# A change to a kernel

A Trainium2 kernel in raw Bass. Each change is traced through the code before it is run; then its result is given, and at the end why.

## The inputs

From the reference program:

~~~python
kernel_name = 'mk_prb_d4_jaxref_r8_68fd24'
~~~

The reference program's inputs, by name, type and shape:

~~~text
L0_attn_x: float32 [1, 1024, 256]
L0_attn_wq: float32 [256, 256]
L0_attn_wk: float32 [256, 256]
L0_attn_wv: float32 [256, 256]
L0_attn_wo: float32 [256, 256]
L0_attn_fq1_w: float32 [16, 16]
L0_attn_fq1_b: float32 [16]
L0_attn_fq2_w: float32 [16, 16]
L0_attn_fq2_b: float32 [16]
L0_attn_fk1_w: float32 [16, 16]
L0_attn_fk1_b: float32 [16]
L0_attn_fk2_w: float32 [16, 16]
L0_attn_fk2_b: float32 [16]
L0_attn_norm_w: float32 [16]
L0_ffn_gate_cp: float32 [2033]
L0_ffn_up_cp: float32 [2033]
L0_ffn_down_cp: float32 [2033]
L1_attn_wq: float32 [256, 2048]
L1_attn_wk: float32 [256, 2048]
L1_attn_wv: float32 [256, 2048]
L1_attn_wo: float32 [2048, 256]
L1_ffn_gate_w: float32 [256, 7]
L1_ffn_expert_bias: float32 [7]
L1_ffn_shared_w1: float32 [1, 256, 256]
L1_ffn_shared_w2: float32 [1, 128, 256]
L1_ffn_routed_w1: float32 [7, 256, 256]
L1_ffn_routed_w2: float32 [7, 128, 256]
L2_attn_Wi: float32 [256, 256]
L2_attn_Wf: float32 [256, 256]
L2_attn_Wg: float32 [256, 256]
L2_attn_Wo: float32 [256, 256]
L2_attn_g_norm_weight: float32 [256]
L2_ffn_weight: float32 [256, 256]
L2_ffn_bias: float32 [256]
L3_attn_W_in: float32 [256, 256]
L3_attn_b_in: float32 [256]
L3_attn_W_gx: float32 [8, 32, 16]
L3_attn_b_gx: float32 [8, 16]
L3_attn_W_ga: float32 [8, 32, 16]
L3_attn_b_ga: float32 [8, 16]
L3_attn_a_real: float32 [128]
L3_attn_a_imag: float32 [128]
L3_attn_W_out: float32 [256, 256]
L3_attn_b_out: float32 [256]
L3_ffn_w_gate_up: float32 [2048, 256]
L3_ffn_w_proj: float32 [256, 1024]
~~~

## The kernel

This version passes the check below. Parts that the changes do not touch are left out, as marked.

~~~python
import numpy as np
from contextlib import ExitStack
import concourse.bass as bass
from concourse import mybir
F32 = mybir.dt.float32
F32R = mybir.dt.float32r
BF16 = mybir.dt.bfloat16
U8 = mybir.dt.uint8
I32 = mybir.dt.int32
ALU = mybir.AluOpType
ACT = mybir.ActivationFunctionType
AX = mybir.AxisListType
P = 128
T, D = 1024, 256
NT = T // P
KD = D // P
BW = 512
NB = T // BW
TPB = BW // P
EPS = 1e-5
H0, DK0 = 16, 16
HG = P // DK0
I0 = 1024
NI = I0 // P
N_CTRL = int(I0 * D / 128.9)
SPB = I0 * D // P
WIN = 5
POW = 4
SPR = WIN * POW
H1, DH = 16, 128
WINDOW = 128
SC1 = float(DH) ** -0.5
ER = 7
E1 = ER + 1
CAP = T // ER
ROUNDS, REST = CAP // 8, CAP % 8
assert ROUNDS % 2 == 0 and REST and ROUNDS // 2 < H1
PAD = -4.0
TAKEN = -2.0
CH = 64
NCH = T // CH
GRP = 64
ROUND = 1.5 * 2.0 ** 23
TWO_PI = float(np.float32(6.2831845))
TINY = 2.0 ** -100
TERN = (2 * I0 * D + D * I0) // P
TG = TERN // GRP
# ... lines 48 to 50 left out
ARENA, ZONE = 22000, 17500
ALL = slice(None)
C_ID, C_CAUSAL, C_BD, C_WIN, C_ONE = 0, 128, 256, 384, 640
C_PAR = 768
C_COS = 770
A_Q, A_K, A_V, A_O = 0, 512, 1024, 1536
A_BD = 2048
A_COL = A_BD + 4 * P
A_END = A_COL + 5
R_LB, R_END = 0, D
B_W, B_LW, B_GW = 0, 4 * KD * D, 4 * KD * D + KD * D
B_GATE = B_GW + KD
B_BIAS = B_GATE + KD * ER
B_END = B_BIAS + 1
D_IN, D_OUT, D_BD, D_COL = 0, KD * D, 2 * KD * D, 2 * KD * D + 2 * KD * 64
D_END = D_COL + 6
def build(nc, dram, out):
    ctx = ExitStack()
    with ctx:
        def sb(name, cols, dt=F32, parts=P):
            return ctx.enter_context(nc.sbuf_tensor(name, [parts, cols], dt))
        def sem(name):
            return ctx.enter_context(nc.semaphore(name))
        x = sb("x", NT * D)[:, :].rearrange("p (t d) -> p t d", t=NT)
        xT = sb("xT", KD * T)[:, :].rearrange("p (k t) -> p k t", k=KD)
        const = sb("const", C_COS)[:, :]
        rows = sb("rows", R_END, parts=1)[:, :]
        lB = sb("lB", B_END)[:, :]
        lD = sb("lD", D_END)[:, :]
# ... lines 80 to 89 left out
        with nc.sbuf_tensor("arena0", [P, ARENA0], F32) as arena0:
            pass
        arena = sb("arena", ARENA)
        zone = sb("zone", ZONE)
        ps = [ctx.enter_context(nc.psum_tensor(f"bank{b}", [P, BW], F32))[:, :] for b in range(8)]
# ... lines 95 to 99 left out
        class Carve:
            def __init__(self, memory, at=0):
                self.memory, self.at = memory, at
            def cols(self, n):
                self.at += n
                assert self.at <= self.memory.shape[1], self.at
                return self.memory[:, self.at - n:self.at]
            def grid(self, a, n):
                return self.cols(a * n).rearrange("p (a n) -> p a n", a=a)
        def parts(pair):
            return [t.bitcast(F32R) for t in pair]
        bank_full = [sem(f"bank{b}_full") for b in range(8)]
        uses, counts, left_by, turn = [0] * 8, {}, [None] * 8, [0]
        class Group:
            pass
        def group(ready, bank=None):
            g, b = Group(), turn[0] % 8 if bank is None else bank
            turn[0] += bank is None
            uses[b] += 1
            counts[ready] = counts.get(ready, 0) + 1
            g.ps, g.full_sem, g.full = ps[b], bank_full[b], (bank_full[b], uses[b])
            g.ready_sem, g.ready, g.free = ready, (ready, counts[ready]), left_by[b]
            left_by[b] = g.ready
            return g
        def groups(ready, *shape):
            if not shape:
                return group(ready)
            return [groups(ready, *shape[1:]) for _ in range(shape[0])]
        def step(ins, done):
            ins.then_inc(done, 1)
            counts[done] = counts.get(done, 0) + 1
            return counts[done]
        x_loaded, const_loaded, spline_loaded, mask_loaded = (
            sem("x_loaded"), sem("const_loaded"), sem("spline_loaded"), sem("mask_loaded"))
        lA_loaded, lB_loaded, lD_loaded, rows_loaded, raw_loaded = (
            sem("lA_loaded"), sem("lB_loaded"), sem("lD_loaded"), sem("rows_loaded"), sem("raw_loaded"))
        dve_done, act_done, pool_done = sem("dve_done"), sem("act_done"), sem("pool_done")
        ln_var, ln_inv, xn_ready, xT_ready, x_added = (
            sem("ln_var"), sem("ln_inv"), sem("xn_ready"), sem("xT_ready"), sem("x_added"))
        spl_x, spl_first, spl_done = sem("spl_x"), sem("spl_first"), sem("spl_done")
        raw0_ready, v0_ready, f2_ready, f1_ready = (
# ... lines 141 to 150 left out
        aff_ready, score_ready, wsel_ready, wcol_ready, topk = (
            sem("aff_ready"), sem("score_ready"), sem("wsel_ready"), sem("wcol_ready"), sem("topk"))
        rope_half, qk_ready, v1_ready, smax_ready, exp_done, rinv_ready, prob_ready, pT_ready, oT1_ready = (
            sem("rope_half"), sem("qk_ready"), sem("v1_ready"), sem("smax_ready"), sem("exp_done"),
            sem("rinv_ready"), sem("prob_ready"), sem("pT_ready"), sem("oT1_ready"))
        w1e_loaded, w2e_loaded = [sem("w1e_loaded0"), sem("w1e_loaded1")], [sem("w2e_loaded0"), sem("w2e_loaded1")]
        esilu_ready, ehid_ready = sem("esilu_ready"), sem("ehid_ready")
# ... lines 158 to 192 left out
        V = [m.cols(SPB) for _ in range(3)]
# ... lines 194 to 212 left out
        def by_group(t):
            return t.rearrange("p (g e) -> p g e", e=GRP)
        def tern_part(n):
            return by_group(w16[:, n * I0:(n + 1) * I0])
        def tern_group(what, n):
            gn = I0 // GRP
            return tern_s[:, what * TG + n * gn:what * TG + (n + 1) * gn].unsqueeze(2).to_broadcast([P, gn, GRP])
        m, z = Carve(arena), Carve(zone)
        xn1 = m.grid(NT, D)
# ... lines 222 to 225 left out
        wv2 = [z.grid(KD, 2 * DH) for _ in range(2)]
        wo2p = [z.cols(D) for _ in range(2)]
        xT1 = [z.grid(KD, T) for _ in range(2)]
        qT1, kT1, v1 = m.cols(T), m.cols(T), m.grid(NT, 2 * DH)
# ... lines 230 to 232 left out
        pT1 = m.cols(NT * 2 * P).rearrange("p (t s q) -> p t s q", t=NT, s=2)
        oT1 = [z.cols(T) for _ in range(2)]
        rsum, rinv, nmax = m.cols(NT), m.cols(NT), m.cols(NT)
        aff, affT = m.grid(NT, ER), m.cols(T)[0:ER, :]
        beats = m.cols(ER * NT * ER).rearrange("p (o t e) -> p o t e", o=ER, t=NT)
# ... lines 238 to 278 left out
        for c in range(NT):
            g_s0.append(groups(st_ready, 4))
            g_gu0.append([(group(silu_ready), group(hid_ready)) for _ in range(NB)])
            g_kv0.append(group(kv_read) if c < NT - 1 else None)
            g_o0.append(group(osq_ready))
        g_down0 = groups(x_added, NT // 2)
        g_oT0 = groups(oT_ready, NB, KD)
        g_wo0 = groups(x_added, NT // 2)
        g_xT[1] = groups(xT_ready, NB, KD)
        g_affT = [group(affT_ready, 3 + b) for b in range(NB)]
        g_aff = group(aff_ready, 5)
        g_sT = [group(topk, 6 + b) for b in range(NB)]
        HEAD0 = dict(uses=list(uses), added=counts[x_added], left=list(left_by))
        PER_HEAD = [0, 0, 2, 2, 2, 2, 3, 3]
        for b in range(8):
            uses[b] += PER_HEAD[b] * H1
        counts[x_added] += 4 * H1
        WSEL = dict(uses=uses[0])
        uses[0] += 1
        EXP0 = dict(uses=list(uses), added=counts[x_added])
        for b in range(8):
            uses[b] += 2 * (E1 // 2)
        counts[x_added] += E1 * 4
        LAST_ADDS = [4 * a + 2 * b + j for b in range(NB) for a in range(2) for j in range(2)]
        left_by = [(x_added, counts[x_added] - 7 + LAST_ADDS.index(b)) for b in range(8)]
        turn[0] = 0
        g_xT[2], g_gate2 = [None] * NB, [[[None] * NB for _ in range(KD)] for _ in range(3)]
# ... lines 306 to 311 left out
        g_bwT = group(bwT_ready)
        g_ffn2 = groups(x_added, NT // 2)
        g_wT3 = groups(wT3_ready, TERN // (8 * P))
        g_ms2 = group(ms2_ready)
        g_wo2 = groups(x_added, NT // 2)
        g_xT[3] = groups(xT_ready, NB, KD)
        g_xh3 = groups(xh_ready, NB, KD)
        g_gate3 = groups(gate3_ready, 2, NB)
        FIRST, SUMS = [(turn[0] + n) % 8 for n in range(4)], [(turn[0] + 4 + n) % 8 for n in range(4)]
        g_gu3 = [[(group(silu_ready, FIRST[2 * b]), group(hid_ready, FIRST[2 * b + 1])) for b in range(NB)] for _ in range(NI)]
        g_out3 = [group(x_added, b) for b in FIRST]
        g_ms3 = group(ms3_ready, FIRST[0])
        g_down3 = [group(x_added, b) for b in SUMS]
        block = ctx.enter_context(nc.Block())
        @block.sync
        def _(sp):
# ... lines 328 to 335 left out
            sp.dma_start(lD, dram["lD"]).then_inc(lD_loaded, 16)
            sp.wait_ge(x_added, HEAD0["added"])
            sp.dma_start(wqk, dram["qk"][0]).then_inc(wqk_loaded, 16)
            sp.dma_start(cosT, dram["cossin"][:, 0:T]).then_inc(cs_loaded, 16)
# ... lines 340 to 345 left out
            def next_weights(h):
                sp.wait_ge(wqk_split, h + 1)
                sp.dma_start(wqk, dram["qk"][h + 1]).then_inc(wqk_loaded, 16)
                sp.wait_ge(wo_split, h + 1)
                sp.dma_start(wo1, dram["wo"][h + 1]).then_inc(wo_loaded, 16)
# ... lines 351 to 371 left out
        def _(pe):
            def reuse(g):
                if g.free:
                    pe.wait_ge(*g.free)
            def turn_xn(layer, xn, b):
                for k in range(KD):
                    g = g_xT[layer][b][k]
                    reuse(g)
                    for tt in range(TPB):
                        t = b * TPB + tt
                        pe.wait_ge(xn_ready, NT * layer + t + 1)
                        last = pe.transpose(g.ps[:, tt * P:(tt + 1) * P], xn[:, t, k * P:(k + 1) * P], ident)
                    last.then_inc(g.full_sem, 1)
            def wide(g, weight, act, b):
                reuse(g)
                for k in range(KD):
                    last = pe.matmul(g.ps, weight(k), act[:, k, b * BW:(b + 1) * BW], start=(k == 0), stop=(k == KD - 1))
                last.then_inc(g.full_sem, 1)
            def tall(g, p, terms):
                reuse(g)
                for tt in range(2):
                    ops = terms(2 * p + tt)
                    for n, (lhs, rhs) in enumerate(ops):
                        last = pe.matmul(g.ps[:, tt * D:(tt + 1) * D], lhs, rhs, start=(n == 0), stop=(n == len(ops) - 1))
                last.then_inc(g.full_sem, 1)
            def tok(t):
                return slice(t * P, (t + 1) * P)
            def split_product(dst, terms, open_end=False):
                for n, ((lhi, llo), (rhi, rlo)) in enumerate(terms):
                    pe.matmul(dst, lhi, rhi, start=(n == 0), stop=False)
                    pe.matmul(dst, lhi, rlo, start=False, stop=False)
                    last = pe.matmul(dst, llo, rhi, start=False, stop=(n == len(terms) - 1 and not open_end))
                return last
            def cut(pair, *at):
                return [t[at] for t in pair]
            pe.wait_ge(spline_loaded, 48)
            for w in range(3):
# ... lines 409 to 443 left out
            for c in range(NT):
# ... lines 445 to 470 left out
                for j in range(4):
                    pe.wait_ge(*g_s0[c][j].ready)
                    for a in range(4):
                        half, par = divmod(a, 2)
                        h = half * HG + 2 * j + par
                        last = pe.matmul(g.ps[:, h * DK0:(h + 1) * DK0], st0[c % 2][:, j, a, :], v0[:, c, h * DK0:(h + 1) * DK0],
                                         start=(c == 0 and j == 0 and a == 0), stop=(j == 3 and a == 3), skip_group_check=True)
                last.then_inc(g.full_sem, 1)
            pe.wait_ge(*g_spl[2][-1][1].ready)
# ... lines 480 to 497 left out
                g = g_affT[b]
                reuse(g)
                for k in range(KD):
                    last = pe.matmul(g.ps[0:ER, :], lB[:, B_GATE + k * ER:B_GATE + (k + 1) * ER], xT[:, k, b * BW:(b + 1) * BW],
                                     start=(k == 0), stop=(k == KD - 1))
                last.then_inc(g.full_sem, 1)
            def project_qk(h, j, pair=None):
                mm, b = 1 - j % 2, j // 2
                if j == 0:
                    pe.wait_ge(wqk_split, h + 1)
                if j < 2 and pair is not None:
                    pe.wait_ge(v1_ready, pair * 4 + (3 + j))
                elif j >= 2 or not isinstance(h, int):
                    pe.wait_ge(rope_half, h * 4 + (j - 1))
                split_product(ps[j % 2], [(cut(parts(wqk2), ALL, tok(mm * KD + k)), cut(parts(xT1), ALL, k, slice(b * BW, (b + 1) * BW)))
                                          for k in range(KD)]).then_inc(qk_full, 1)
            def project_v(pair, p):
                if p == 0:
                    pe.wait_ge(wv_split, pair + 1)
                if p < 2:
                    pe.wait_ge(rope_half, pair * 8 + (3 + p))
                else:
                    pe.wait_ge(v1_ready, pair * 4 + (p - 1))
                for tt in range(2):
                    last = split_product(ps[p % 2][:, tt * D:(tt + 1) * D], [(cut(parts(xT1), ALL, k, tok(2 * p + tt)), cut(parts(wv2), ALL, k))
                                                                             for k in range(KD)])
                last.then_inc(v_full, 1)
            def scores(h, gs):
                for g in gs:
                    pe.wait_ge(qk_ready, h * 4 + (2 if g < 2 else 4))
                    if g >= 2:
                        pe.wait_ge(smax_ready, h * 4 + (g - 1))
                    for tt in range(2):
                        t = 2 * g + tt
                        lo = P if t == 0 else 0
                        last = pe.matmul(ps[2 + g % 2][:, tt * 2 * P + lo:(tt + 1) * 2 * P], qT1[:, tok(t)],
                                         kT1[:, t * P - P + lo:t * P + P], start=True, stop=True)
                    last.then_inc(bank_full[2 + g % 2], 1)
            def turn_probs(h, g):
                pe.wait_ge(exp_done, h * 4 + (g + 1))
                if g >= 2:
                    pe.wait_ge(pT_ready, h * 4 + (g - 1))
                for tt in range(2):
                    for s in range(2):
                        t = 2 * g + tt
                        if t or s:
                            last = pe.transpose(ps[4 + g % 2][:, tok(2 * tt + s)], S1[:, t, tok(s)], ident)
                last.then_inc(bank_full[4 + g % 2], 1)
            def weigh_values(h, pair, c, g):
                mine = slice(c * DH, (c + 1) * DH)
                pe.wait_ge(pT_ready, h * 4 + (g + 1))
                if g % 2 == 0:
                    pe.wait_ge(x_added, h * 4 + (HEAD0["added"] - 1 + g // 2))
                if g == 0:
                    pe.wait_ge(v1_ready, pair * 4 + 4)
                for tt in range(2):
                    t = 2 * g + tt
                    if t:
                        pe.matmul(ps[6 + g // 2][:, tok(t % TPB)], v1[:, t - 1, mine], pT1[:, t, 0, :], start=True, stop=False)
                    last = pe.matmul(ps[6 + g // 2][:, tok(t % TPB)], v1[:, t, mine], pT1[:, t, 1, :], start=(t == 0), stop=True)
                if g % 2:
                    last.then_inc(bank_full[6 + g // 2], 1)
            def project_out(h, p):
                if p == 0:
                    pe.wait_ge(wo_split, h + 1)
                pe.wait_ge(oT1_ready, h * 2 + (p // 2 + 1))
                if p == 1:
                    pe.wait_ge(oT1_ready, h * 2 + 2)
                if p >= 2:
                    pe.wait_ge(x_added, h * 4 + (HEAD0["added"] + p - 1))
                for tt in range(2):
                    last = split_product(ps[6 + p % 2][:, tt * D:(tt + 1) * D], [(cut(parts(oT1), ALL, tok(2 * p + tt)), parts(wo2p))])
                last.then_inc(bank_full[6 + p % 2], 1)
            def head(pair, c, more=True, more_v=True):
                h, next_pair = pair * 2 + c, None if c else pair
                if more:
                    project_qk(h + 1, 0, next_pair)
                scores(h, [2])
                if more:
                    project_qk(h + 1, 1, next_pair)
                scores(h, [3])
                turn_probs(h, 0)
                turn_probs(h, 1)
                if more:
                    project_qk(h + 1, 2)
                weigh_values(h, pair, c, 0)
                turn_probs(h, 2)
                if more:
                    project_qk(h + 1, 3)
                weigh_values(h, pair, c, 1)
                turn_probs(h, 3)
                weigh_values(h, pair, c, 2)
                weigh_values(h, pair, c, 3)
                if c and more_v:
                    project_v(pair + 1, 0)
                if more:
                    scores(h + 1, [0, 1])
                for p in range(NT // 2):
                    project_out(h, p)
                    if c and more_v and p < NT // 2 - 1:
                        project_v(pair + 1, p + 1)
            pe.wait_ge(*g_xT[1][NB - 1][KD - 1].ready)
            for left in HEAD0["left"][0:2]:
                pe.wait_ge(*left)
            for j in range(4):
# ... lines 603 to 611 left out
            for b in range(NB):
# ... lines 613 to 616 left out
                last.then_inc(g.full_sem, 1)
            for left in HEAD0["left"]:
                pe.wait_ge(*left)
            scores(0, [0, 1])
# ... lines 621 to 625 left out
            pe.wait_ge(wsel_ready, 1)
            pe.wait_ge(x_added, EXP0["added"])
            for t in range(NT):
                last = pe.transpose(ps[0][:, t * ER:(t + 1) * ER], wT1[:, tok(t)], ident[0:ER, 0:ER])
            last.then_inc(bank_full[0], 1)
            pe.wait_ge(wcol_ready, 1)
            with pe.Fori(0, E1 // 2) as i:
                for a in range(2):
                    pe.wait_ge(w1e_split[a], i + 1)
                    for j in range(4):
                        b, n = divmod(j, 2)
                        pe.wait_ge(x_added, i * 8 + (EXP0["added"] + 4 * a + j - 7))
                        split_product(ps[4 * a + j], [(cut(parts(w1e2[a]), ALL, tok(k * KD + n)), cut(parts(xT1), ALL, k, slice(b * BW, (b + 1) * BW)))
                                                      for k in range(KD)]).then_inc(bank_full[4 * a + j], 1)
                for a in range(2):
                    pe.wait_ge(w2e_split[a], i + 1)
                    for j in range(4):
                        pe.wait_ge(ehid_ready, i * 4 + (2 * a + j // 2 + 1))
                        for tt in range(2):
                            last = split_product(ps[4 * a + j][:, tt * D:(tt + 1) * D], [(cut(parts(ehid2), ALL, a, tok(2 * j + tt)), parts(w2e2[a]))])
                        last.then_inc(bank_full[4 * a + j], 1)
            def gate2(n, half, b):
                base = B_W + (1, 0, 2)[n] * KD * D + half * P
                wide(g_gate2[n][half][b], lambda k: lB[:, base + k * D:base + k * D + P], xT, b)
# ... lines 650 to 714 left out
            def hidden_of(q):
                for b in range(NB):
                    for n, g in enumerate(g_gu3[q][b]):
                        reuse(g)
                        for k in range(KD):
                            weight = gu_T[:, k, n * I0 + q * P:n * I0 + (q + 1) * P].bitcast(F32R)
                            for m, part in enumerate(parts(xT3)):
                                last = pe.matmul(g.ps, weight, part[:, k, b * BW:(b + 1) * BW], start=(k == 0 and m == 0), stop=(k == KD - 1 and m == 1))
                        last.then_inc(g.full_sem, 1)
# ... lines 724 to 742 left out
            for k, (part, ready) in enumerate(((hre, hre3_ready), (him, h3_ready))):
                pe.wait_ge(ready, 1)
                for p, g in enumerate(g_out3):
                    if k == 0:
                        reuse(g)
                    for tt in range(2):
                        last = pe.matmul(g.ps[:, tt * D:(tt + 1) * D], part[:, tok(2 * p + tt)], lD[:, D_OUT + k * D:D_OUT + (k + 1) * D],
                                         start=(k == 0 and tt == 0), stop=(k == 1 and tt == 1), skip_group_check=True)
                    if k == 1:
                        last.then_inc(g.full_sem, 1)
# ... lines 753 to 760 left out
        def _(act):
            act.dma_start(const, dram["const"]).then_inc(const_loaded, 16)
            act.dma_start(rows, dram["rows"]).then_inc(rows_loaded, 16)
            def keep_xT(layer, blocks=range(NB)):
                for b in blocks:
                    for k in range(KD):
                        g = g_xT[layer][b][k]
                        act.wait_ge(*g.full)
                        act.activation(xT[:, k, b * BW:(b + 1) * BW], g.ps, ACT.Copy).then_inc(g.ready_sem, 1)
# ... lines 770 to 791 left out
            for mm in range(4):
                for b in range(NB):
# ... lines 794 to 798 left out
                    if mm < KD:
                        act.activation(f2s[:, n % 2, :], g.ps, ACT.Identity, scale=DK0 ** -0.5, bias=small[:, 8:9]).then_inc(g.ready_sem, 1)
                    else:
                        act.activation(f2s[:, n % 2, :], g.ps, ACT.Identity, bias=lA[:, A_COL + 3:A_COL + 4]).then_inc(g.ready_sem, 1)
            for p in range(NT // 2):
# ... lines 804 to 829 left out
                for k in range(KD):
                    g = g_oT0[b][k]
                    act.wait_ge(*g.full)
                    act.activation(oT0[:, k, b * BW:(b + 1) * BW], g.ps, ACT.Copy, scale=lA[:, A_COL + 4:A_COL + 5]).then_inc(g.ready_sem, 1)
            for b in range(NB):
                for k in range(KD):
                    g, at = g_xT[1][b][k], slice(b * BW, (b + 1) * BW)
                    act.wait_ge(*g.full)
                    act.activation(xT1[0][:, k, at].bitcast(F32R), g.ps, ACT.Copy).then_inc(xT_hi, 1)
                    act.activation(xT[:, k, at], g.ps, ACT.Copy).then_inc(xT1_kept, 1)
            def round_wv(pair):
                act.wait_ge(wv_loaded, pair * 16 + 16)
                if not isinstance(pair, int):
                    act.wait_ge(v_full, pair * 4)
                act.activation(wv2[0].bitcast(F32R), wv1.rearrange("p (k c) -> p k c", k=KD), ACT.Copy).then_inc(wv_hi, 1)
            def keep_v(pair):
                for p in range(NT // 2):
                    act.wait_ge(v_full, pair * 4 + (p + 1))
                    act.activation(v1[:, 2 * p:2 * p + 2, :], ps[p % 2].rearrange("p (t d) -> p t d", t=2), ACT.Copy).then_inc(v1_ready, 1)
            def keep_pT(h, g):
                act.wait_ge(bank_full[4 + g % 2], h * 2 + (HEAD0["uses"][4 + g % 2] + g // 2 + 1))
                if g == 0:
                    act.activation(pT1[:, 0, 1, :], ps[4][:, P:2 * P], ACT.Copy)
                    act.activation(pT1[:, 1, :, :], ps[4][:, 2 * P:4 * P].rearrange("p (s q) -> p s q", s=2), ACT.Copy).then_inc(pT_ready, 1)
                else:
                    act.activation(pT1[:, 2 * g:2 * g + 2, :, :], ps[4 + g % 2].rearrange("p (t s q) -> p t s q", t=2, s=2), ACT.Copy).then_inc(pT_ready, 1)
            def keep_oT(h, b):
                act.wait_ge(bank_full[6 + b], h * 3 + (HEAD0["uses"][6 + b] + 1))
                act.activation(oT1[0][:, b * BW:(b + 1) * BW].bitcast(F32R), ps[6 + b], ACT.Copy).then_inc(oT1_hi, 1)
            def keep_raw(h, j):
                act.wait_ge(qk_full, h * 4 + (j + 1))
                if not isinstance(h, int):
                    act.wait_ge(qk_ready, h * 4 + (j - 3))
                act.activation(qraw[:, j, :], ps[j % 2], ACT.Copy).then_inc(raw_kept, 1)
            def round_wqk(h):
                act.wait_ge(wqk_loaded, h * 16 + 16)
                if not isinstance(h, int) or h:
                    act.wait_ge(qk_full, h * 4)
                act.activation(wqk2[0].bitcast(F32R), wqk, ACT.Copy).then_inc(wqk_hi, 1)
            def round_wo(h):
                act.wait_ge(wo_loaded, h * 16 + 16)
                act.wait_ge(bank_full[7], h * 3 + HEAD0["uses"][7])
                act.activation(wo2p[0].bitcast(F32R), wo1, ACT.Copy).then_inc(wo_hi, 1)
            def head(pair, c, more=True, more_v=True):
                h = pair * 2 + c
                for g in range(4):
                    act.wait_ge(smax_ready, h * 4 + (g + 1))
                    for t in (2 * g, 2 * g + 1):
                        lo = P if t == 0 else 0
                        last = act.activation(S1[:, t, lo:], S1[:, t, lo:], ACT.Exp, scale=-1.0, bias=nmax[:, t:t + 1], accum_out=rsum[:, t:t + 1])
                    last.then_inc(exp_done, 1)
                    if more and g >= 2:
                        keep_raw(h + 1, g - 2)
                keep_pT(h, 0)
                keep_pT(h, 1)
                round_wo(h)
                if more_v and not c:
                    round_wv(pair + 1)
                if more:
                    keep_raw(h + 1, 2)
                keep_pT(h, 2)
                if more:
                    keep_raw(h + 1, 3)
                keep_oT(h, 0)
                keep_pT(h, 3)
                keep_oT(h, 1)
                if more_v:
                    round_wqk(h + 2)
                    if c:
                        keep_v(pair + 1)
# ... lines 900 to 904 left out
            for j in range(4):
                keep_raw(0, j)
            round_wqk(1)
            keep_v(0)
# ... lines 909 to 913 left out
            with act.Fori(0, E1 // 2) as i:
                for a in range(2):
                    act.wait_ge(w1e_loaded[a], i * 16 + 16)
                    act.wait_ge(bank_full[4 * a + 3], i * 2 + EXP0["uses"][4 * a + 3])
                    act.activation(w1e2[a][0].bitcast(F32R), w1e[a], ACT.Copy).then_inc(w1e_hi[a], 1)
                for a in range(2):
                    act.wait_ge(w2e_loaded[a], i * 16 + 16)
                    act.activation(w2e2[a][0].bitcast(F32R), w2e[a], ACT.Copy).then_inc(w2e_hi[a], 1)
                for a in range(2):
                    for b in range(NB):
                        act.wait_ge(bank_full[4 * a + 2 * b + 1], i * 2 + (EXP0["uses"][4 * a + 2 * b + 1] + 1))
                        act.activation(esilu[:, a, b * BW:(b + 1) * BW], ps[4 * a + 2 * b + 1], ACT.Silu).then_inc(esilu_ready, 1)
                    for b in range(NB):
# ... lines 927 to 944 left out
            for n, g in enumerate(g_wT3):
                act.wait_ge(*g.full)
                ps16 = g.ps.bitcast(BF16)
                if n < 4:
                    act.activation(gu_T[:, :, n * BW:(n + 1) * BW].bitcast(F32R), ps16.rearrange("p (k r) -> p k r", k=KD), ACT.Copy).then_inc(g.ready_sem, 1)
                else:
                    act.activation(pr_T[:, :, (n - 4) * P:(n - 3) * P].bitcast(F32R), ps16.rearrange("p (q d) -> p q d", q=NI), ACT.Copy).then_inc(g.ready_sem, 1)
            act.wait_ge(*g_ms2.ready)
# ... lines 953 to 971 left out
            def silu_of(q):
                for b in range(NB):
                    n = q * NB + b
                    g = g_gu3[q][b][0]
                    act.wait_ge(*g.full)
                    if n >= 2:
                        act.wait_ge(hid_ready, NI * NB + n - 1)
                    act.activation(silu3[:, n % 2, :], g.ps, ACT.Silu).then_inc(g.ready_sem, 1)
            def keep_hidden(q):
                for b in range(NB):
                    n = q * NB + b
                    act.wait_ge(*g_gu3[q][b][1].ready)
                    if n >= 2:
                        act.wait_ge(hsq_ready, n)
                    act.activation(hsq3[:, n % 2, :], hid3[:, n % 4, :], ACT.Square)
                    if q >= 3:
                        act.wait_ge(hid3_used, q - 2)
                    act.activation(hid3p[0][:, q % 3, b * BW:(b + 1) * BW].bitcast(F32R), hid3[:, n % 4, :], ACT.Copy).then_inc(hid3_hi, 1)
# ... lines 990 to 1025 left out
        def _(dve):
            def chain(ins):
                dve.wait_ge(dve_done, step(ins, dve_done))
            def after(k):
                dve.wait_ge(dve_done, k)
            def measure(tiles):
                for t in tiles:
                    step(dve.bn_stats(stats[:, t, :], x[:, t, :]), dve_done)
            def normalise(layer, xn, b):
                after(counts[dve_done])
                for t in range(b * TPB, (b + 1) * TPB):
                    k = step(dve.bn_aggr(mv[:, t, :], stats[:, t, :]), dve_done)
                after(k)
                inv = slice(b * TPB, (b + 1) * TPB)
                dve.tensor_scalar(lnw[:, inv], mv[:, inv, 1], EPS, None, ALU.add).then_inc(ln_var, 1)
                dve.wait_ge(ln_inv, NB * layer + b + 2)
                for t in range(b * TPB, (b + 1) * TPB):
                    dve.tensor_scalar(xn[:, t, :], x[:, t, :], mv[:, t, 0:1], lnw[:, t:t + 1], ALU.subtract, ALU.mult).then_inc(xn_ready, 1)
            def add_pair(g, p):
                dve.wait_ge(*g.full)
                dve.tensor_tensor(x[:, 2 * p:2 * p + 2, :], x[:, 2 * p:2 * p + 2, :],
                                  g.ps.rearrange("p (t d) -> p t d", t=2), ALU.add).then_inc(g.ready_sem, 1)
            def x_is(value):
                dve.wait_ge(x_added, value)
            dve.wait_ge(spline_loaded, 48)
            for c in range(SPB // BW):
                at = slice(c * BW, (c + 1) * BW)
                dve.tensor_tensor(win[0:3 * SPR, at], win[0:3 * SPR, at], phase[0:3 * SPR, at], ALU.mult).then_inc(spl_x, 1)
            def second_cubics(w):
                for c in range(SPB // BW):
                    g = g_spl[w][c][1]
                    dve.wait_ge(*g.full)
                    dve.wait_ge(*g_spl[w][c][0].ready)
                    dve.copy_predicated(V[w][:, c * BW:(c + 1) * BW], smask[:, w // 2, c * BW:(c + 1) * BW], g.ps).then_inc(g.ready_sem, 1)
# ... lines 1060 to 1100 left out
            def sums_of_squares(c):
                dve.wait_ge(*g_o0[c].ready)
                dve.tensor_reduce(oss[:, 0, c * H0:(c + 1) * H0], osq[:, c % 2, :].rearrange("p (h e) -> p h e", e=DK0),
                                  AX.X, ALU.add).then_inc(oms_ready, 1)
# ... lines 1105 to 1160 left out
            def hold():
                dve.sem_inc(held, 1)
            def take_eight(r):
                dve.wait_ge(topk, r * 2 + NB)
                hold()
                dve.max(top8, sT[:, 0:T]).then_inc(topk, 1)
                dve.wait_ge(topk, r * 2 + (NB + 1))
                hold()
                dve.match_replace(sT[:, 0:T], top8, sT[:, 0:T], TAKEN).then_inc(topk, 1)
            def rotate(h, j):
                dst_b = j // 2
                at = slice(dst_b * BW, (dst_b + 1) * BW)
                dve.wait_ge(raw_kept, h * 4 + (j + 1))
                if not isinstance(h, int):
                    dve.wait_ge(qk_ready, h * 4 + (j - 3))
                dve.tensor_tensor(qsin[0:64, j, :], ps[j % 2][64:128, :], sinT[64:128, at], ALU.mult)
                dve.tensor_tensor(qsin[64:128, j, :], ps[j % 2][0:64, :], sinT[0:64, at], ALU.mult).then_inc(rope_half, 1)
            def row_max(h, g):
                dve.wait_ge(bank_full[2 + g % 2], h * 2 + (HEAD0["uses"][2 + g % 2] + g // 2 + 1))
                hold()
                for tt in range(2):
                    t = 2 * g + tt
                    lo = P if t == 0 else 0
                    last = dve.tensor_tensor_reduce(S1[:, t, lo:], ps[2 + g % 2][:, tt * 2 * P + lo:(tt + 1) * 2 * P], winmask[:, lo:],
                                                    -SC1, 3.0e38, ALU.add, ALU.min, nmax[:, t:t + 1])
                last.then_inc(smax_ready, 1)
            def rest_of_oT(h, b):
                dve.wait_ge(oT1_hi, h * 2 + (b + 1))
                at = slice(b * BW, (b + 1) * BW)
                dve.tensor_tensor(oT1[1][:, at].bitcast(F32R), ps[6 + b], oT1[0][:, at], ALU.subtract).then_inc(oT1_ready, 1)
            def add_head(h, p):
                dve.wait_ge(bank_full[6 + p % 2], h * 3 + (HEAD0["uses"][6 + p % 2] + 2 + p // 2))
                dve.wait_ge(x_added, h * 4 + (HEAD0["added"] + p - 3))
                for tt in range(2):
                    t = 2 * p + tt
                    last = dve.scalar_tensor_tensor(out=x[:, t, :], in0=ps[6 + p % 2][:, tt * D:(tt + 1) * D], scalar=rinv[:, t:t + 1],
                                                    in1=x[:, t, :], op0=ALU.mult, op1=ALU.add)
                last.then_inc(x_added, 1)
            def weigh_tokens():
                dve.wait_ge(topk, NB + 2 * ROUNDS)
                chain(dve.max(top8, sT[:, 0:T]))
                chain(dve.memset(top8[:, REST:], PAD))
                step(dve.match_replace(sT, top8, sT, TAKEN), dve_done)
                chain(dve.tensor_scalar(sT0, sT0, 0.0, None, ALU.max))
                dve.scalar_tensor_tensor(out=wT1, in0=sT[:, 0:T], scalar=TAKEN, in1=sT0, op0=ALU.is_equal, op1=ALU.mult).then_inc(wsel_ready, 1)
            def head(h, more, choose):
                for g in range(4):
                    row_max(h, g)
                if not more:
                    weigh_tokens()
                if more:
                    rotate(h + 1, 0)
                    rotate(h + 1, 1)
                if choose:
                    take_eight(h * 2)
                if more:
                    rotate(h + 1, 2)
                    rotate(h + 1, 3)
                dve.wait_ge(exp_done, h * 4 + 4)
                dve.reciprocal(rinv, rsum).then_inc(rinv_ready, 1)
                for b in range(NB):
                    rest_of_oT(h, b)
                if choose:
                    take_eight(h * 2 + 1)
                dve.wait_ge(rinv_ready, h + 1)
                for p in range(4):
                    add_head(h, p)
            dve.wait_ge(cs_loaded, 32)
            for j in range(4):
                rotate(0, j)
            dve.memset(beats, 0.0).then_inc(beats_clear, 1)
            dve.wait_ge(*g_aff.full)
# ... lines 1233 to 1258 left out
            chain(dve.memset(wcol, 1.0))
            dve.wait_ge(bank_full[0], WSEL["uses"] + 1)
            dve.tensor_copy(wcol[:, 0:ER, :], ps[0][:, 0:NT * ER].rearrange("p (t e) -> p e t", t=NT)).then_inc(wcol_ready, 1)
            dve.wait_ge(wcol_ready, 1)
            def hidden_pair(i):
                for a in range(2):
                    for b in range(NB):
                        dve.wait_ge(bank_full[4 * a + 2 * b], i * 2 + (EXP0["uses"][4 * a + 2 * b] + 1))
                        dve.wait_ge(esilu_ready, i * 4 + (2 * a + b + 1))
                        dve.tensor_tensor(ehid[:, a, b * BW:(b + 1) * BW], ps[4 * a + 2 * b], esilu[:, a, b * BW:(b + 1) * BW], ALU.mult).then_inc(eprod_ready, 1)
                    for b in range(NB):
                        at = slice(b * BW, (b + 1) * BW)
                        dve.wait_ge(ehid_hi, i * 4 + (2 * a + b + 1))
                        dve.tensor_tensor(ehid2[1][:, a, at].bitcast(F32R), ehid[:, a, at], ehid2[0][:, a, at], ALU.subtract).then_inc(ehid_ready, 1)
            def add_expert(i, a, j, before):
                dve.wait_ge(bank_full[4 * a + j], i * 2 + (EXP0["uses"][4 * a + j] + 2))
                dve.wait_ge(x_added, before)
                for tt in range(2):
                    t = 2 * j + tt
                    last = dve.scalar_tensor_tensor(out=x[:, t, :], in0=ps[4 * a + j][:, tt * D:(tt + 1) * D], scalar=wcol[:, i * 2 + a, t:t + 1],
                                                    in1=x[:, t, :], op0=ALU.mult, op1=ALU.add)
                last.then_inc(x_added, 1)
            with dve.Fori(0, E1 // 2 - 1) as i:
                hidden_pair(i)
                for a in range(2):
                    for j in range(4):
                        add_expert(i, a, j, i * 8 + (EXP0["added"] + 4 * a + j - 3))
            hidden_pair(E1 // 2 - 1)
            for n, bank in enumerate(LAST_ADDS):
                a, j = divmod(bank, 4)
                add_expert(E1 // 2 - 1, a, j, EXP0["added"] + 4 * E1 - 8 + (n - 1 if a else 0))
                if a:
                    x_is(EXP0["added"] + 4 * E1 - 7 + n)
                    measure((2 * j, 2 * j + 1))
                if n % 4 == 3:
# ... lines 1294 to 1319 left out
            def add_scaled(g, p, scale):
                dve.wait_ge(*g.full)
                for tt in range(2):
                    t = 2 * p + tt
                    last = dve.scalar_tensor_tensor(out=x[:, t, :], in0=g.ps[:, tt * D:(tt + 1) * D], scalar=scale[:, t:t + 1], in1=x[:, t, :],
                                                    op0=ALU.mult, op1=ALU.add)
                last.then_inc(g.ready_sem, 1)
            def rest_of_xT3(b):
                for k in range(KD):
                    g, at = g_xT[3][b][k], slice(b * BW, (b + 1) * BW)
                    dve.wait_ge(xT_hi, NB * KD + KD * b + k + 1)
                    dve.tensor_tensor(xT3[1][:, k, at].bitcast(F32R), g.ps, xT3[0][:, k, at], ALU.subtract).then_inc(g.ready_sem, 1)
# ... lines 1332 to 1340 left out
            def rest_of_hidden(q):
                for b in range(NB):
                    n = q * NB + b
                    at = slice(b * BW, (b + 1) * BW)
                    dve.wait_ge(hid3_hi, n + 1)
                    dve.tensor_tensor(hid3p[1][:, q % 3, at].bitcast(F32R), hid3[:, n % 4, :], hid3p[0][:, q % 3, at], ALU.subtract).then_inc(hid3_split, 1)
            def hidden(q):
                for b in range(NB):
                    n = q * NB + b
                    g1, g = g_gu3[q][b]
                    dve.wait_ge(*g.full)
                    dve.wait_ge(*g1.ready)
                    if n >= 4:
                        dve.wait_ge(hid3_split, n - 3)
                    dve.tensor_tensor(hid3[:, n % 4, :], g.ps, silu3[:, n % 2, :], ALU.mult).then_inc(g.ready_sem, 1)
                if q:
                    rest_of_hidden(q - 1)
            def whole(dst, src):
                return dve.tensor_scalar(dst, src, ROUND, ROUND, ALU.add, ALU.subtract)
            rest_of_xT3(1)
            xr, xi, gx, ga, mag, msq, tau, theta = c3[0:8]
# ... lines 1362 to 1437 left out
        def _(pool):
            def chain(ins):
                pool.wait_ge(pool_done, step(ins, pool_done))
            def inverse_deviations(layer):
                for b in range(NB):
                    pool.wait_ge(ln_var, NB * layer + b + 1)
                    pool.tensor_tensor(lnw[:, b * TPB:(b + 1) * TPB], lnw[:, b * TPB:(b + 1) * TPB], minus_half, ALU.pow).then_inc(ln_inv, 1)
# ... lines 1445 to 1452 left out
                chain(pool.tensor_tensor(t0, t0, w, ALU.subtract))
                pool.tensor_tensor(w, w, t0, ALU.add).then_inc(tern_ready, 1)
                pool.wait_ge(tern_ready, n + 1)
            def rest(pair, whole):
                return pool.tensor_tensor(pair[1].bitcast(F32R), whole, pair[0], ALU.subtract)
            def turn_qk(h, js):
                for j in js:
                    at = slice((j // 2) * BW, (j // 2 + 1) * BW)
                    pool.wait_ge(raw_kept, h * 4 + (j + 1))
                    pool.tensor_tensor(qraw[:, j, :], qraw[:, j, :], cosT[:, at], ALU.mult).then_inc(cos_done, 1)
                    pool.wait_ge(cos_done, h * 4 + (j + 1))
                    pool.wait_ge(rope_half, h * 4 + (j + 1))
                    pool.tensor_tensor((kT1, qT1)[j % 2][:, at], qraw[:, j, :], qsin[:, j, :], ALU.add).then_inc(qk_ready, 1)
            def rest_of_wqk(h):
                pool.wait_ge(wqk_hi, h + 1)
                rest(wqk2, wqk).then_inc(wqk_split, 1)
            def rest_of_wv(pair):
                pool.wait_ge(wv_hi, pair + 1)
                rest(wv2, wv1.rearrange("p (k c) -> p k c", k=KD)).then_inc(wv_split, 1)
            def rest_of_wo(h):
                pool.wait_ge(wo_hi, h + 1)
                rest(wo2p, wo1).then_inc(wo_split, 1)
            inverse_deviations(1)
            pool.wait_ge(cs_loaded, 32)
            rest_of_wqk(0)
# ... lines 1478 to 1480 left out
            def beside_head(h):
                turn_qk(h + 1, (0, 1))
                rest_of_wo(h)
                turn_qk(h + 1, (2, 3))
# ... lines 1485 to 1525 left out
def halves(w):
    k, n = w.shape
    return w.reshape(k // P, P, n).transpose(1, 0, 2).reshape(P, -1)
def spline_plan():
    n = I0 * D
    t = np.linspace(0.0, N_CTRL - 1.0, n, dtype=np.float64)
    seg = np.clip(np.floor(t).astype(np.int64), 0, N_CTRL - 2).reshape(SPB, P)
    first = seg[:, 0]
    past = (seg - first[:, None]).T
    assert past.min() == 0 and past.max() == 1
    points = np.clip(first[None, :] - 1 + np.arange(WIN)[:, None], 0, N_CTRL - 1)
    phi = t.reshape(SPB, P)[:, 0] - first
    delta = (N_CTRL - 1.0) / (n - 1)
    cubic = 0.5 * np.array([[0, -1, 2, -1], [2, 0, -5, 3], [0, 1, 4, -3], [0, 0, -1, 1]], np.float64)
    choose = [[1, 0, 0, 0], [1, 1, 0, 0], [1, 2, 1, 0], [1, 3, 3, 1]]
    basis = np.zeros((3 * SPR, 3, 2, P))
    for s in range(2):
        z = np.arange(P) * delta - s
        for k in range(4):
            for c in range(POW):
                row = sum(cubic[k, n_] * choose[n_][c] * z ** (n_ - c) for n_ in range(c, POW))
                for w in range(3):
                    basis[w * SPR + (k + s) * POW + c, w, s] = row
    return points, phi, past, basis
def kernel(**inputs):
    import concourse.bacc as bacc
# ... lines 1552 to 1558 left out
    for name, order in (("gate", order_gu), ("up", order_gu), ("down", order_dn)):
        cp = a[f"L0_ffn_{name}_cp"]
        win.append(np.repeat(cp[points[:, order]], POW, axis=0))
        phase.append(np.tile(phi[order][None] ** np.arange(POW)[:, None], (WIN, 1)))
# ... lines 1563 to 1575 left out
    cossin = np.concatenate([np.tile(np.cos(freq), (2, 1)), np.concatenate([np.sin(freq), -np.sin(freq)], 0)], 1).astype(f32)
    rst = np.tile((np.arange(T) % CH != 0).astype(f32), (P, 1))
# ... lines 1578 to 1583 left out
    lA += [np.tile(a[f"L0_attn_{c}"], HG)[:, None] for c in ("fq1_b", "fq2_b", "fk1_b", "fk2_b", "norm_w")]
# ... lines 1585 to 1592 left out
    bias3 = np.tile(a["L3_attn_b_out"], (P, 1))
# ... lines 1594 to 1616 left out
    dram = {k[3:]: nc.dram_tensor(k, v.shape, mybir.dt.from_np(v.dtype), kind="ExternalInput").ap()
            for k, v in arrays.items()}
    out = nc.dram_tensor("out", (NT, P, D), F32, kind="ExternalOutput").ap()
# ... lines 1620 to 1623 left out
~~~

## The check

Each version is built for the chip and then run in the instruction-level simulator with its race detector on. The run must end, and the outputs must be finite and agree with the reference within bounds. A version can fail by a data race, a semaphore race, a deadlock, NaN or inf, wrong values, a read of memory that it has not written, or a refusal by the build. The simulator fills memory that was never written with NaN and refuses most reads of bytes that still belong to an earlier tile.

## Change 1, to the kernel above

~~~diff
--- before.py
+++ after.py
@@ -125,6 +125,8 @@
             if not shape:
                 return group(ready)
             return [groups(ready, *shape[1:]) for _ in range(shape[0])]
+        def first(n):
+            return isinstance(n, int) and n == 0
         def step(ins, done):
             ins.then_inc(done, 1)
             counts[done] = counts.get(done, 0) + 1
@@ -289,7 +291,8 @@
         g_aff = group(aff_ready, 5)
         g_sT = [group(topk, 6 + b) for b in range(NB)]
         HEAD0 = dict(uses=list(uses), added=counts[x_added], left=list(left_by))
-        PER_HEAD = [0, 0, 2, 2, 2, 2, 3, 3]
+        PER_HEAD = [0, 0, 2, 2, 3, 3, 2, 2]
+        OUT1 = [6, 7, 4, 5]
         for b in range(8):
             uses[b] += PER_HEAD[b] * H1
         counts[x_added] += 4 * H1
@@ -507,7 +510,7 @@
                     pe.wait_ge(wqk_split, h + 1)
                 if j < 2 and pair is not None:
                     pe.wait_ge(v1_ready, pair * 4 + (3 + j))
-                elif j >= 2 or not isinstance(h, int):
+                elif j >= 2 or not first(h):
                     pe.wait_ge(rope_half, h * 4 + (j - 1))
                 split_product(ps[j % 2], [(cut(parts(wqk2), ALL, tok(mm * KD + k)), cut(parts(xT1), ALL, k, slice(b * BW, (b + 1) * BW)))
                                           for k in range(KD)]).then_inc(qk_full, 1)
@@ -535,7 +538,9 @@
                     last.then_inc(bank_full[2 + g % 2], 1)
             def turn_probs(h, g):
                 pe.wait_ge(exp_done, h * 4 + (g + 1))
-                if g >= 2:
+                if g < 2:
+                    pe.wait_ge(x_added, h * 4 + (HEAD0["added"] - 1 + g))
+                else:
                     pe.wait_ge(pT_ready, h * 4 + (g - 1))
                 for tt in range(2):
                     for s in range(2):
@@ -547,7 +552,7 @@
                 mine = slice(c * DH, (c + 1) * DH)
                 pe.wait_ge(pT_ready, h * 4 + (g + 1))
                 if g % 2 == 0:
-                    pe.wait_ge(x_added, h * 4 + (HEAD0["added"] - 1 + g // 2))
+                    pe.wait_ge(x_added, h * 4 + (HEAD0["added"] - 3 + g // 2))
                 if g == 0:
                     pe.wait_ge(v1_ready, pair * 4 + 4)
                 for tt in range(2):
@@ -560,14 +565,14 @@
             def project_out(h, p):
                 if p == 0:
                     pe.wait_ge(wo_split, h + 1)
-                pe.wait_ge(oT1_ready, h * 2 + (p // 2 + 1))
-                if p == 1:
+                if p < 2:
+                    pe.wait_ge(oT1_ready, h * 2 + (p + 1))
+                if p == 2:
                     pe.wait_ge(oT1_ready, h * 2 + 2)
-                if p >= 2:
-                    pe.wait_ge(x_added, h * 4 + (HEAD0["added"] + p - 1))
+                bank = OUT1[p]
                 for tt in range(2):
-                    last = split_product(ps[6 + p % 2][:, tt * D:(tt + 1) * D], [(cut(parts(oT1), ALL, tok(2 * p + tt)), parts(wo2p))])
-                last.then_inc(bank_full[6 + p % 2], 1)
+                    last = split_product(ps[bank][:, tt * D:(tt + 1) * D], [(cut(parts(oT1), ALL, tok(2 * p + tt)), parts(wo2p))])
+                last.then_inc(bank_full[bank], 1)
             def head(pair, c, more=True, more_v=True):
                 h, next_pair = pair * 2 + c, None if c else pair
                 if more:
@@ -839,7 +844,7 @@
                     act.activation(xT[:, k, at], g.ps, ACT.Copy).then_inc(xT1_kept, 1)
             def round_wv(pair):
                 act.wait_ge(wv_loaded, pair * 16 + 16)
-                if not isinstance(pair, int):
+                if not first(pair):
                     act.wait_ge(v_full, pair * 4)
                 act.activation(wv2[0].bitcast(F32R), wv1.rearrange("p (k c) -> p k c", k=KD), ACT.Copy).then_inc(wv_hi, 1)
             def keep_v(pair):
@@ -847,28 +852,28 @@
                     act.wait_ge(v_full, pair * 4 + (p + 1))
                     act.activation(v1[:, 2 * p:2 * p + 2, :], ps[p % 2].rearrange("p (t d) -> p t d", t=2), ACT.Copy).then_inc(v1_ready, 1)
             def keep_pT(h, g):
-                act.wait_ge(bank_full[4 + g % 2], h * 2 + (HEAD0["uses"][4 + g % 2] + g // 2 + 1))
+                act.wait_ge(bank_full[4 + g % 2], h * 3 + (HEAD0["uses"][4 + g % 2] + g // 2 + 1))
                 if g == 0:
                     act.activation(pT1[:, 0, 1, :], ps[4][:, P:2 * P], ACT.Copy)
                     act.activation(pT1[:, 1, :, :], ps[4][:, 2 * P:4 * P].rearrange("p (s q) -> p s q", s=2), ACT.Copy).then_inc(pT_ready, 1)
                 else:
                     act.activation(pT1[:, 2 * g:2 * g + 2, :, :], ps[4 + g % 2].rearrange("p (t s q) -> p t s q", t=2, s=2), ACT.Copy).then_inc(pT_ready, 1)
             def keep_oT(h, b):
-                act.wait_ge(bank_full[6 + b], h * 3 + (HEAD0["uses"][6 + b] + 1))
+                act.wait_ge(bank_full[6 + b], h * 2 + (HEAD0["uses"][6 + b] + 1))
                 act.activation(oT1[0][:, b * BW:(b + 1) * BW].bitcast(F32R), ps[6 + b], ACT.Copy).then_inc(oT1_hi, 1)
             def keep_raw(h, j):
                 act.wait_ge(qk_full, h * 4 + (j + 1))
-                if not isinstance(h, int):
+                if not first(h):
                     act.wait_ge(qk_ready, h * 4 + (j - 3))
                 act.activation(qraw[:, j, :], ps[j % 2], ACT.Copy).then_inc(raw_kept, 1)
             def round_wqk(h):
                 act.wait_ge(wqk_loaded, h * 16 + 16)
-                if not isinstance(h, int) or h:
+                if not first(h):
                     act.wait_ge(qk_full, h * 4)
                 act.activation(wqk2[0].bitcast(F32R), wqk, ACT.Copy).then_inc(wqk_hi, 1)
             def round_wo(h):
                 act.wait_ge(wo_loaded, h * 16 + 16)
-                act.wait_ge(bank_full[7], h * 3 + HEAD0["uses"][7])
+                act.wait_ge(bank_full[5], h * 3 + HEAD0["uses"][5])
                 act.activation(wo2p[0].bitcast(F32R), wo1, ACT.Copy).then_inc(wo_hi, 1)
             def head(pair, c, more=True, more_v=True):
                 h = pair * 2 + c
@@ -878,8 +883,8 @@
                         lo = P if t == 0 else 0
                         last = act.activation(S1[:, t, lo:], S1[:, t, lo:], ACT.Exp, scale=-1.0, bias=nmax[:, t:t + 1], accum_out=rsum[:, t:t + 1])
                     last.then_inc(exp_done, 1)
-                    if more and g >= 2:
-                        keep_raw(h + 1, g - 2)
+                    if more and g in (1, 2):
+                        keep_raw(h + 1, g - 1)
                 keep_pT(h, 0)
                 keep_pT(h, 1)
                 round_wo(h)
@@ -1171,7 +1176,7 @@
                 dst_b = j // 2
                 at = slice(dst_b * BW, (dst_b + 1) * BW)
                 dve.wait_ge(raw_kept, h * 4 + (j + 1))
-                if not isinstance(h, int):
+                if not first(h):
                     dve.wait_ge(qk_ready, h * 4 + (j - 3))
                 dve.tensor_tensor(qsin[0:64, j, :], ps[j % 2][64:128, :], sinT[64:128, at], ALU.mult)
                 dve.tensor_tensor(qsin[64:128, j, :], ps[j % 2][0:64, :], sinT[0:64, at], ALU.mult).then_inc(rope_half, 1)
@@ -1189,11 +1194,12 @@
                 at = slice(b * BW, (b + 1) * BW)
                 dve.tensor_tensor(oT1[1][:, at].bitcast(F32R), ps[6 + b], oT1[0][:, at], ALU.subtract).then_inc(oT1_ready, 1)
             def add_head(h, p):
-                dve.wait_ge(bank_full[6 + p % 2], h * 3 + (HEAD0["uses"][6 + p % 2] + 2 + p // 2))
+                bank = OUT1[p]
+                dve.wait_ge(bank_full[bank], h * PER_HEAD[bank] + (HEAD0["uses"][bank] + PER_HEAD[bank]))
                 dve.wait_ge(x_added, h * 4 + (HEAD0["added"] + p - 3))
                 for tt in range(2):
                     t = 2 * p + tt
-                    last = dve.scalar_tensor_tensor(out=x[:, t, :], in0=ps[6 + p % 2][:, tt * D:(tt + 1) * D], scalar=rinv[:, t:t + 1],
+                    last = dve.scalar_tensor_tensor(out=x[:, t, :], in0=ps[bank][:, tt * D:(tt + 1) * D], scalar=rinv[:, t:t + 1],
                                                     in1=x[:, t, :], op0=ALU.mult, op1=ALU.add)
                 last.then_inc(x_added, 1)
             def weigh_tokens():
@@ -1206,11 +1212,10 @@
             def head(h, more, choose):
                 for g in range(4):
                     row_max(h, g)
+                    if more and g in (1, 2):
+                        rotate(h + 1, g - 1)
                 if not more:
                     weigh_tokens()
-                if more:
-                    rotate(h + 1, 0)
-                    rotate(h + 1, 1)
                 if choose:
                     take_eight(h * 2)
                 if more:
@@ -1462,6 +1467,8 @@
                     pool.tensor_tensor(qraw[:, j, :], qraw[:, j, :], cosT[:, at], ALU.mult).then_inc(cos_done, 1)
                     pool.wait_ge(cos_done, h * 4 + (j + 1))
                     pool.wait_ge(rope_half, h * 4 + (j + 1))
+                    if j % 2 == 0 and not first(h):
+                        pool.wait_ge(bank_full[2 + j // 2], h * 2 + HEAD0["uses"][2 + j // 2])
                     pool.tensor_tensor((kT1, qT1)[j % 2][:, at], qraw[:, j, :], qsin[:, j, :], ALU.add).then_inc(qk_ready, 1)
             def rest_of_wqk(h):
                 pool.wait_ge(wqk_hi, h + 1)
~~~

### Trace

1. Hunks in order.
- `first(n)`: true only for Python int 0.
- `PER_HEAD` becomes [0,0,2,2,3,3,2,2]; `OUT1 = [6,7,4,5]` gives the output banks.
- `project_qk`: its test becomes `not first(h)`.
- `turn_probs` g<2: new `x_added` waits for banks 4 and 5.
- `weigh_values`: offset -1 becomes -3, banks 6 and 7.
- `project_out`: new banks, `x_added` waits dropped.
- `round_wv`, `keep_raw`, `round_wqk`, `rotate`: `first`.
- `keep_pT`, `keep_oT`, `round_wo`: multipliers 3, 2, and bank 5.
- ACT and DVE heads: raw/rotate 0 and 1 move one score group earlier.
- `add_head`: bank from `OUT1`.
- `turn_qk`: new wait on `bank_full[2]` or `[3]`.

2. `PER_HEAD` against increments. Banks 4 and 5: `turn_probs` g=0,2 or 1,3 gives two, and `project_out` p=2 or 3 gives the third. Banks 6 and 7: one from `weigh_values` at g=1 or 3, one from p=0 or 1, so two. Write A for `HEAD0["added"]` and U for the bank's `HEAD0["uses"]`. `keep_pT(h,g)` waits 3h+U+1 or +2: for h=0 U+1 and U+2, for h=7 U+22 and U+23, for h=15 U+46 and U+47. `keep_oT(h,b)` waits 2h+U+1, the value increment. `add_head` waits U+3h+3 on banks 4/5 and U+2h+2 on 6/7, each the output increment. All match.

3. Is bank 4 or 5 overwritten before its last reader? Head h-1 raises `x_added` to A+4h-3, -2, -1, 0 for p=0..3, on banks 6, 7, 4, 5. `turn_probs(h,0)` waits A+4h-1, the add from bank 4; g=1 waits A+4h, the add from bank 5. At h=0 these are A-1 and A, already met, and `for left in HEAD0["left"]` covered the banks. g=2 and 3 wait for `pT_ready` 4h+1 and 4h+2, the ACT copies of g=0 and 1. The skipped quarter at t=0 is never read, since `keep_pT` g=0 starts at P. Closed.

4. Banks 6 and 7: `weigh_values` g=0 waits A+4h-3 (p=0, bank 6), g=2 waits A+4h-2 (p=1, bank 7). Both exact.

5. `project_out` lost `x_added` waits. p=0 writes bank 6 after `oT1_ready` 2h+1, whose increment sits on the DVE subtract reading `ps[6]`; that subtract waits on `oT1_hi`, so ACT is done too. p=1 waits 2h+2, covering bank 7. p=2 and 3 write banks 4 and 5, last read by `keep_pT(h,2)` and `(h,3)`; PE already waited `pT_ready` 4h+4 in `weigh_values(h,...,3)`. Their tokens 4..7 need the second half of `oT1`, present after 2h+2. No reader is left.

6. `round_wo(h)` overwrites `wo2p[0]`. Its last reader is now `project_out(h-1,3)` on bank 5, whose count is U+3h. The wait is 3h+U: the right increment. The Trainium skill's TensorE page states that matmuls complete in program order, so p=0..2 are done as well.

7. `first` changes. For a loop expression the test equals the old one; for int h>0 waits are added. `keep_raw(15,0)` would wait `qk_ready` 57, the result of `turn_qk(14,(0,..))`, done long before. `round_wqk(1)` still waits `qk_full` 4. `round_wv(k)` waits `v_full` 4k, met by the previous pair's projections. `project_qk` with h=0 still skips. Only satisfied waits were added.

8. Can the earlier raw and rotate deadlock? In head h, PE issues qk(h+1,0), scores 2, qk(h+1,1), scores 3. ACT: exp 0, exp 1, raw 0, exp 2, raw 1, exp 3. DVE: row_max 0, 1, rotate 0, row_max 2, rotate 1, row_max 3. Raw 0 needs `qk_full` 4h+5, first in PE's head, blocked only on weights and the previous head's bank 0 readers. Rotate 0 needs raw 0, which needs `smax_ready` 4h+2, raised by row_max 1 ahead of it. Raw 1 needs qk(h+1,1), after scores 2, which needs `smax_ready` 4h+1. Rotate 1 needs exp 2, which needs row_max 2, ahead of it. Row_max 3 needs scores 3, with `smax_ready` 4h+2. No cycle; h=0 uses `v1_ready` 3 and 4 from `keep_v(0)`, done before the loop.

9. Moving rotate removed an order: formerly rotate(h+1,0) followed row_max(h,3), so all scores of h had read `kT1` and `qT1`. Can `turn_qk(h+1,0)` overwrite them? It writes `kT1` tiles 0..3. Score group 2 reads tiles 3..5, group 3 tiles 5..7. The new wait is `bank_full[2]` at 2(h+1)+U, raised by group 2 of head h. That covers tile 3, and PE order covers groups 0 and 1. j=1 writes `qT1` tiles 0..3, read by groups 0 and 1; Pool passed the j=0 wait before issuing it. j=2 writes `kT1` tiles 4..7 and waits `bank_full[3]` at 2(h+1)+U, group 3. j=3 writes `qT1` 4..7 behind it. For h+1=1 the values are U+2; for 15, U+30. Correct.

10. Could `scores(h+1,[0,1])` hit bank 3 while row_max(h,3) reads? `qk_ready` 4h+6 no longer implies row_max 3. PE has earlier passed `turn_probs(h,3)`, waiting `exp_done` 4h+4, which ACT raises after `smax_ready` 4h+4. Ordered. Semaphore view: `bank_full[3]` may already stand one higher when Pool waits at j=2, but all its increments come from PE in order, and the waited one is always passed.

11. `qsin` and `qraw` reuse: rotate(h+1,0) waits `qk_ready` 4h+1, after Pool's read of slot 0. `ps[0]`: ACT reads first, DVE after `raw_kept`; qk(h+1,2) waits `rope_half` 4h+5, the rotate-0 increment. One bank, one engine at a time. In Pool, `rest_of_wo(h)` between turns needs `round_wo`, which does not need Pool's j=2.

12. After the heads: ACT's expert loop waits `bank_full[7]` at EXP0 uses before writing `w1e2[1]`. That count formerly meant `project_out(15,3)` and now means p=1, so p=2 and 3 may still read `oT1` and `wo2p`. Does `w1e2[1]` share bytes with those? Its allocation is in left-out lines 238 to 278, and ACT lines 909 to 913 and the SP loads are left out too. For a=0 the printed wait is on bank 3, scores only, so the printed loop does not rely on bank 7 for a general end-of-heads fence. Nothing printed shows an overlap. PE and DVE are safe: `pe.wait_ge(x_added, EXP0["added"])`.

13. Legality: `ps[bank]` has the same shapes, DVE reads one PSUM tensor, and Pool only waits on a PE semaphore without touching PSUM. No new memory.

14. Weighing: counts, bank reuse and the moved rotate all close on exact increments. The riskiest new access is Pool's early write of `kT1`, closed by `pool.wait_ge(bank_full[2 + j // 2], ...)`. What remains is the weakened bank 7 meaning at the experts' start, behind unseen lines. The forecast is a pass.

Verdict before the run: it passes the check (chance of passing: 79 in 100).

### Result

The version passed the check.

## Why change 1 passed

A near version failed with a data race:

~~~text
RaceCondition: Single-core race (core 0)
WRITE(arena) without proper synchronization with prior op READ(arena) which is PE instruction #667, but this WRITE is only synchronized with PE instructions through #666.
Prior Instruction I-1156 :  PE Matmult wait:S[smax_ready]>=R[PE_tmp_1153] out=[dt.float32@bank2_set:[[512, 128], [1, 256]]] in=[dt.float32@arena_set+6784:[[22000, 128], [1, 256]], dt.float32@arena_set+5888:[[22000, 128], [1, 128]]] start_tensor_calc=True stop_tensor_calc=True tile_size=(128, 128) tile_position=(0, 0) 
[cut]
~~~

From that version to this one (the hunks that bear on the fault; 5 others are left out):

~~~diff
--- before.py
+++ after.py
@@ -1466,4 +1468,6 @@
                     pool.wait_ge(cos_done, h * 4 + (j + 1))
                     pool.wait_ge(rope_half, h * 4 + (j + 1))
+                    if j % 2 == 0 and not first(h):
+                        pool.wait_ge(bank_full[2 + j // 2], h * 2 + HEAD0["uses"][2 + j // 2])
                     pool.tensor_tensor((kT1, qT1)[j % 2][:, at], qraw[:, j, :], qsin[:, j, :], ALU.add).then_inc(qk_ready, 1)
             def rest_of_wqk(h):
~~~

The riskiest place is `kT1`. DVE now runs `rotate(h + 1, 0)` right after `row_max(h, 1)`. Before the change it followed `row_max(h, 3)`, whose `bank_full` wait proved that every score matmul of head h had read its operands. With the early rotate, `raw_kept` and `rope_half` let Pool reach `turn_qk(h + 1, (0, 1))` while score group 2 is unread.

The guard is `pool.wait_ge(bank_full[2 + j // 2], h * 2 + HEAD0["uses"][2 + j // 2])`. For j=0 it stands for group 2 of the previous head, for j=2 for group 3.

The near version lacks that wait. Its message names a PE read whose output is bank 2, waiting on `smax_ready`, with operands at arena 6784 (256 columns) and 5888 (128 columns). Those fit t=4: `qT1` starts at 5888 - 512 = 5376, `kT1` at 5376 + 1024 = 6400, and 6784 is column 384. The j=0 write covers columns 0 to 511, so it overlaps 384 to 511. The writing instruction is cut off, so Pool's j=0 add is likely. PE #666 is likely the last matmul of `project_qk(h + 1, 0)`.

The rule, from message and code: a write must follow a wait that covers the reading matmul itself. A chip run of that race is not run.

The trace in hindsight. Step 9 decided it: it saw that the moved rotate removed an order, and closed tile 3 with the new Pool wait. The recounted values hold, U+2 for head 1 and U+30 for head 15.

Step 7 says "for int h>0 waits are added". That is false for `round_wqk`: its old test, `not isinstance(h, int) or h`, already waited there, so it gains none. The step's values 57 and 4 are right. Step 1 says that raw and rotate 0 and 1 move one score group earlier on ACT and DVE. That is false for `rotate(h + 1, 0)`: it moves from after `row_max(h, 3)` to after `row_max(h, 1)`, two groups earlier. Steps 8 and 9 use the right order.

Step 12 rested on left-out allocations; the pass shows no race was reported there, which settles that doubt for the simulator only. The passing version has no second fault that the trace named.

To carry over. When a producer step is moved earlier in a software pipeline, list the reads that its old position had implicitly proved finished, and check that the writer of those buffers is still ordered after each such read, as by a wait that covers it.
